# A change to a kernel

A Trainium2 kernel in raw Bass. Each change is traced through the code before it is run; then its result is given, and at the end why.

## The inputs

From the reference program:

~~~python
kernel_name = 'mk_decoder_preln_d2_seqx_r8_1da5e3'
~~~

The reference program's inputs, by name, type and shape:

~~~text
x: float32 [32, 64, 256]
ctx_2048: float32 [32, 64, 256]
L0_attn_wq_codes: float32 [256, 2048]
L0_attn_wq_scales: float32 [8, 2048]
L0_attn_bq: float32 [2048]
L0_attn_wk_codes: float32 [256, 2048]
L0_attn_wk_scales: float32 [8, 2048]
L0_attn_bk: float32 [2048]
L0_attn_wv_codes: float32 [256, 2048]
L0_attn_wv_scales: float32 [8, 2048]
L0_attn_bv: float32 [2048]
L0_attn_wo_codes: float32 [2048, 256]
L0_attn_wo_scales: float32 [64, 256]
L0_attn_bo: float32 [256]
L0_xattn_wq: float32 [256, 2048]
L0_xattn_wk: float32 [256, 512]
L0_xattn_wv: float32 [256, 512]
L0_xattn_wo: float32 [2048, 256]
L0_xattn_wk_ctx: float32 [256, 512]
L0_xattn_wv_ctx: float32 [256, 512]
L0_xattn_q_norm_w: float32 [128]
L0_xattn_k_norm_w: float32 [128]
L0_ffn_w_gate: float32 [256, 1024]
L0_ffn_w_up: float32 [256, 1024]
L0_ffn_w_down: float32 [1024, 256]
L1_attn_Wq: float32 [256, 256]
L1_attn_Wk: float32 [256, 64]
L1_attn_Wv: float32 [256, 64]
L1_attn_Wo: float32 [256, 256]
L1_ffn_gate_weight: float32 [32, 256]
L1_ffn_gate_up_proj: float32 [32, 192, 256]
L1_ffn_down_proj: float32 [32, 256, 96]
L1_ffn_similarity: float32 [32, 32]
~~~

## The kernel

This version passes the check below. Parts that the changes do not touch are left out, as marked.

~~~python
import numpy as np
from contextlib import ExitStack, contextmanager
import concourse.bass as bass
from concourse import mybir
F32 = mybir.dt.float32
F16 = mybir.dt.float16
I32 = mybir.dt.int32
BF16 = mybir.dt.bfloat16
ALU = mybir.AluOpType
ACT = mybir.ActivationFunctionType
AX = mybir.AxisListType
P = 128
B, S, D = 32, 64, 256
TOKENS = B * S
KD = D // P
TILES = TOKENS // P
SUBS = 4
STEPS = TILES // SUBS
TOK = SUBS * P
# ... lines 20 to 22 left out
        self.sem = core.sem(name)
# ... lines 24 to 33 left out
CHUNK = 1024
class Region:
    def __init__(self, core, at):
        self.arena, (self.next, self.end) = core.arena, at
    def take(self, shape, dt):
# ... lines 39 to 49 left out
        return view[0:shape[0]]
class Core:
    def __init__(self, nc, ctx, ins, out):
        self.nc, self.ctx, self.ins, self.out = nc, ctx, ins, out
# ... lines 54 to 57 left out
        self.x = base.take([P, TILES, D], F32)
        self.staging = base.take([P, 2, CHUNK], F32)
        self.ident = base.take([P, P], F32)
        self.headmask = base.take([P, 8], F32)
        self.stats = base.take([P, TILES, 6], F32)
        self.meanvar = base.take([P, TILES, 2], F32)
        self.rstd = base.take([P, TILES, 1], F32)
        self.root = base.take([P, 3, TILES], F32)
        self.s_staged = [self.sem("staged0"), self.sem("staged1")]
        self.s_split = self.sem("split")
        self.own = self.sem("split_hi")
        self.passed = self.sem("passed")
    def sem(self, name):
        handle = self.nc.alloc_semaphore(name)
        self.sems.append(handle)
        return handle
    @contextmanager
    def stage(self):
        kept, self.sems = self.sems, []
        yield
# ... lines 78 to 85 stand in the diff
        if j >= 2:
            sp.wait_ge(core.s_split, j - 1)
        core.nc.sync.dma_start(core.staging[0:src.shape[0], j % 2, 0:src.shape[1]], src).then_inc(core.s_staged[j % 2], 16)
def split_weights(core, pool, jobs, first, own):
    nc = core.nc
    for j, (src, hi, lo) in enumerate(jobs, first):
        raw = core.staging[0:src.shape[0], j % 2, 0:src.shape[1]]
        pool.wait_ge(core.s_staged[j % 2], 16 * (j // 2 + 1))
        nc.gpsimd.tensor_copy(hi, raw).then_inc(own, 1)
        pool.wait_ge(own, j + 1)
        nc.gpsimd.tensor_tensor(lo, raw, hi, ALU.subtract).then_inc(core.s_split, 1)
        pool.wait_ge(core.s_split, j + 1)
RSQRT_STEPS = 12
def rsqrt(core, dve, tally, i, k, var, eps, out, tmp):
    nc = core.nc
    v, t, u = (tmp[:, j, 0:out.shape[1]] for j in range(3))
    def step(instruction):
# ... lines 103 to 107 left out
    step(nc.vector.tensor_scalar(v, var, eps, None, ALU.add))
    step(nc.vector.tensor_scalar(t.bitcast(I32), v.bitcast(I32), 1, None, ALU.logical_shift_right))
    step(nc.vector.tensor_scalar(out.bitcast(I32), t.bitcast(I32), -1.0, float(0x5F3759DF), ALU.mult, ALU.add))
    for _ in range(3):
        step(nc.vector.scalar_tensor_tensor(out=t, in0=out, scalar=-0.5, in1=v, op0=ALU.mult, op1=ALU.mult))
        step(nc.vector.tensor_tensor(u, t, out, ALU.mult))
        step(nc.vector.scalar_tensor_tensor(out=out, in0=u, scalar=1.5, in1=out, op0=ALU.add, op1=ALU.mult))
# ... lines 115 to 117 left out
def settle(core, dve, name):
    nc = core.nc
    settled = Tally(core, name + "_settled", 0)
    for t in range(TILES):
        nc.vector.bn_aggr(core.meanvar[:, t, :], core.stats[:, t, :]).then_inc(settled.sem, 1)
    rsqrt(core, dve, settled, 0, TILES, core.meanvar[:, :, 1], LN_EPS, core.rstd[:, :, 0], core.root)
def normalise(core, dve, out, tile):
    return core.nc.vector.tensor_scalar(out, core.x[:, tile, :], core.meanvar[:, tile, 0:1], core.rstd[:, tile, :],
                                        ALU.subtract, ALU.mult)
# ... lines 127 to 150 left out
ATTN_PER_GROUP = 3 * KD + 1
# ... lines 152 to 169 left out
def attn_stage(core, w, jobs=(), first=0):
# ... lines 171 to 176 left out
    xnorm = sb([P, SUBS, D])
# ... lines 178 to 188 left out
    sem = lambda name: core.sem("attn_" + name)
    x_in = [sem(f"x_in{j}") for j in range(STEPS)]
# ... lines 191 to 193 left out
    s_normed, s_turned, s_hi, s_lo, s_biased = (sem(c) for c in ("normed", "x_turned", "x_hi", "x_lo", "biased"))
    q_ready, k_ready, v_ready, q_kept, k_kept, v_hi, v_lo = (sem(c) for c in ("q_ready", "k_ready", "v_ready", "q_kept", "k_kept", "v_hi", "v_lo"))
    scored, maxed, shifted, exped, summed, inverse, probs = (sem(c) for c in ("scored", "maxed", "shifted", "exped", "summed", "inverse", "probs"))
    turned, pT_hi, pT_lo, mixed, o_hi, o_lo, projected, added = (sem(c) for c in ("probs_turned", "pT_hi", "pT_lo", "mixed", "o_hi", "o_lo", "projected", "added"))
    s_stats, s_meaned = sem("stats"), sem("meaned")
# ... lines 199 to 211 left out
    with nc.Block() as block:
        @block.sync
        def _(sp):
            for j, (src, sc, dst) in enumerate(raw):
                if j >= ATTN_RAWS:
                    sp.wait_ge(s_made, j - ATTN_RAWS + 1)
                to, ts = (q[:, j % ATTN_RAWS, 0:int(np.prod(src.shape[1:]))] for q in (codes, scales))
                if len(src.shape) == 3:
                    to, ts = (q.rearrange("p (t d) -> p t d", d=D) for q in (to, ts))
                sp.dma_start(to, src).then_inc(s_raw[j % ATTN_RAWS], 16)
                for b in range(P // ATTN_BLOCK):
                    sp.dma_start(ts[b * ATTN_BLOCK:(b + 1) * ATTN_BLOCK], sc[b].partition_broadcast(ATTN_BLOCK)).then_inc(s_raw[j % ATTN_RAWS], 16)
            stage_weights(core, sp, jobs, first)
        @block.tensor
        def _(pe):
# ... lines 227 to 314 left out
        def _(act):
# ... lines 316 to 365 left out
        def _(dve):
# ... lines 367 to 373 left out
            def stats(tiles):
# ... lines 375 to 448 left out
        def _(pool):
            def make(j):
                src, sc, dst = raw[j]
                pool.wait_ge(s_raw[j % ATTN_RAWS], 80 * (j // ATTN_RAWS + 1))
                a, b = (q[:, j % ATTN_RAWS, 0:int(np.prod(src.shape[1:]))] for q in (codes, scales))
                if len(src.shape) == 3:
                    a, b = (q.rearrange("p (t d) -> p t d", d=D) for q in (a, b))
                nc.gpsimd.tensor_tensor(dst, a, b, ALU.mult).then_inc(s_made, 1)
            for j in range(ATTN_PER_GROUP):
                make(j)
            done, later = ATTN_PER_GROUP, 0
            for n in range(1, ATTN_UNITS + 1):
                u = n - 1
                for j in range(done, min(len(raw), done + 2)):
                    make(j)
                    done += 1
                pool.wait_ge(inverse, u + 1)
                after(pool, turned, u - 1)
                nc.gpsimd.tensor_tensor(prob[:, u % 2], e[:, u % 2], spread(inv[:, u % 2, :], S), ALU.mult).then_inc(probs, 1)
                if LATE <= u < LATE + TILES:
                    pool.wait_ge(s_normed, u - LATE + 1)
                    pool.wait_ge(s_small, ATTN_SMALL)
                    nc.gpsimd.tensor_tensor(core.x[:, u - LATE, :], core.x[:, u - LATE, :], bo, ALU.add).then_inc(s_biased, 1)
                if u >= ATTN_HEADS + LATE and later < len(jobs):
                    split_weights(core, pool, jobs[later:later + 1], first + later, core.own)
                    later += 1
            assert later == len(jobs) and done == len(raw)
# ... lines 476 to 481 left out
CROSS_TURNS = 2 + CROSS_KVH
# ... lines 483 to 485 left out
class CrossWeights:
# ... lines 487 to 490 left out
    def jobs(self, core):
# ... lines 492 to 500 left out
def cross_stage(core, w, jobs=(), first=0):
# ... lines 502 to 508 left out
    x_lo = tally("x_lo", SUBS)
# ... lines 510 to 518 left out
    turned, turn_kept = tally("turned", SUBS * CROSS_TURNS), tally("turn_kept", SUBS * CROSS_TURNS)
# ... lines 520 to 531 left out
    with ExitStack() as own:
# ... lines 533 to 536 left out
        xnorm = sb("xnorm", [P, 2, D], F32)
# ... lines 538 to 555 left out
        block = own.enter_context(nc.Block())
# ... lines 557 to 568 left out
        def _(sp):
            for n, name in enumerate(("cos", "sin", "L0_xattn_q_norm_w", "L0_xattn_k_norm_w")):
                sp.dma_start(raw[:, n, :], core.ins[name]).then_inc(s_const, 16)
            sp.dma_start(maskf[:, :], core.ins["mask"]).then_inc(s_const, 16)
            stage_weights(core, sp, jobs, first)
        @block.tensor
        def _(pe):
# ... lines 576 to 586 left out
            def body(i, alive):
                for t in range(CROSS_UNITS):
# ... lines 589 to 596 left out
                    if alive(k):
                        src = cT if g % 2 == 0 else xT
# ... lines 599 to 658 left out
        def _(act):
# ... lines 660 to 720 left out
        def _(dve):
# ... lines 722 to 734 left out
            def body(i, alive):
                for t in range(CROSS_UNITS):
# ... lines 737 to 743 left out
                    if alive(k) and g == 0:
                        dve.wait_ge(x_hi.sem, x_hi.at(i, s + 1))
                        nc.vector.tensor_tensor(xT[1][:, s % 2], ps[:, TQ[s % 2], 0:D].rearrange("p (c q) -> p c q", c=KD),
                                                xT[0][:, s % 2], ALU.subtract).then_inc(x_lo.sem, 1)
                    k, s, g = unit(t, L_PROJ)
                    if alive(k):
                        for u in made_at(g):
# ... lines 751 to 753 left out
                            dve.wait_ge(turned.sem, turned.at(i, CROSS_TURNS * (s - 2) + u + 1))
# ... lines 755 to 763 left out
                    if alive(k):
# ... lines 765 to 769 left out
                        nc.vector.tensor_tensor(shift[:, k % 2], sc, spread(top[:, k % 2, :], CROSS_KEYS), ALU.subtract).then_inc(shifted.sem, 1)
# ... lines 771 to 783 left out
                    if alive(k):
                        dve.wait_ge(o_hi.sem, o_hi.at(i, k + 1))
                        nc.vector.tensor_tensor(oT[1][:, k % 2].rearrange("p r (b q) -> p b r q", b=2),
                                                ps[:, O, :].rearrange("p (b r q) -> p b r q", b=2, r=CROSS_REP),
                                                oT[0][:, k % 2].rearrange("p r (b q) -> p b r q", b=2), ALU.subtract).then_inc(o_lo.sem, 1)
# ... lines 789 to 804 left out
        def _(pool):
# ... lines 806 to 811 left out
            for i in range(STEPS + 1):
                alive = (lambda k: k >= 0) if i == 0 else (lambda k: k < 0) if i == STEPS else (lambda k: True)
                for t in range(CROSS_UNITS):
                    k, s, g = unit(t, L_SCALE)
                    if alive(k):
                        if g == 0:
                            pool.wait_ge(rooted.sem, rooted.at(i, RSQRT_STEPS * (s + 1)))
                        for u in turns_at(g):
# ... lines 820 to 822 left out
                            nc.gpsimd.tensor_tensor(a4, a4, spread(rms[:, s % 2, u * CROSS_KVH:(u + 1) * CROSS_KVH], CROSS_HD), ALU.mult).then_inc(scaled.sem, 1)
                    k, s, g = unit(t, L_PROB)
                    if alive(k):
                        pool.wait_ge(inverse.sem, inverse.at(i, k + 1))
                        pool.wait_ge(p_turned.sem, p_turned.at(i, k - 1))
                        nc.gpsimd.tensor_tensor(prob[:, k % 2], e[:, k % 2], spread(inv[:, k % 2, :], CROSS_KEYS), ALU.mult).then_inc(probs.sem, 1)
# ... lines 829 to 842 left out
                    if alive(k) and g == 0:
                        tile = i * SUBS + s
                        src = cRaw[:, s % 2]
# ... lines 846 to 848 left out
                        nc.gpsimd.tensor_copy(cT[0][:, s % 2], src).then_inc(c_hi.sem, 1)
                        pool.wait_ge(c_hi.sem, c_hi.at(i, s + 1))
                        nc.gpsimd.tensor_tensor(cT[1][:, s % 2], src, cT[0][:, s % 2], ALU.subtract).then_inc(c_lo.sem, 1)
                        if tile + 2 < TILES:
                            pool.wait_ge(c_lo.sem, c_lo.at(i, s + 1))
                            load_context(tile + 2)
                    if i < STEPS:
                        a, b = (len(jobs) * (i * CROSS_UNITS + t + c) // (STEPS * CROSS_UNITS) for c in (0, 1))
                        split_weights(core, pool, jobs[a:b], first + a, core.own)
FFN_FF = 1024
FFN_FFT = FFN_FF // P
FFN_MEMBERS = 4
FFN_UNITS = STEPS * FFN_FFT
FFN_SETS = FFN_UNITS // FFN_MEMBERS
FFN_LAG = 9
class FfnWeights:
    def __init__(self, region):
        self.gate = [region.take([P, KD, FFN_FF], F16) for p in range(2)]
        self.up = [region.take([P, KD, FFN_FF], F16) for p in range(2)]
        self.down = [region.take([P, FFN_FFT, D], F16) for p in range(2)]
    def jobs(self, core):
        out = []
        for name, w in (("L0_ffn_w_gate", self.gate), ("L0_ffn_w_up", self.up)):
            for k in range(KD):
                out += chunks(core.ins[name][k * P:(k + 1) * P, :], [q[:, k, :] for q in w])
# ... lines 874 to 880 stand in the diff
    sb = lambda shape, dt=F32: region.take(shape, dt)
    xnorm = sb([P, SUBS, D])
    xT = [sb([P, 2, KD, TOK], F16) for p in range(2)]
    silu = sb([P, 2, TOK])
    h = sb([P, 2, FFN_MEMBERS, TOK])
    mag = sb([P, 2, FFN_MEMBERS, TOK])
    beats = sb([P, 3, 2, TOK], F16)
    wins = sb([P, 2, 2, TOK], F16)
# ... lines 889 to 927 stand in the diff
            def gated(k):
                dve.wait_ge(s_silu, k + 1)
                dve.wait_ge(s_up, k + 1)
                if k >= 2 * FFN_MEMBERS:
                    dve.wait_ge(s_hi, k - 2 * FFN_MEMBERS + 1)
                    dve.wait_ge(s_lo, k - 2 * FFN_MEMBERS + 1)
                nc.vector.tensor_tensor(h[:, k // FFN_MEMBERS % 2, k % FFN_MEMBERS], ps[:, U[k % 2], :], silu[:, k % 2], ALU.mult).then_inc(s_h, 1)
            def compare_pairs(g):
                m = mag[:, g % 2]
                dve.wait_ge(s_mag, FFN_MEMBERS * (g + 1))
                nc.vector.tensor_tensor(beats[:, 0], m[:, 0:4:2], m[:, 1:4:2], ALU.is_ge).then_inc(s_beats, 1)
                dve.wait_ge(s_kept, FFN_MEMBERS * g)
# ... lines 940 to 949 left out
            def vote(g):
# ... lines 951 to 953 left out
                nc.vector.tensor_tensor(votes[:, 1], w0[:, 1], b0[:, 0], ALU.subtract).then_inc(s_votes, 1)
                nc.vector.tensor_tensor(votes[:, 2], b0[:, 1], w1[:, 0], ALU.subtract).then_inc(s_votes, 1)
                nc.vector.tensor_tensor(votes[:, 3], b0[:, 1], w1[:, 1], ALU.add).then_inc(s_votes, 1)
            def keep(g):
                dve.wait_ge(s_votes, VOTES * (g + 1))
                dve.wait_ge(s_mag, FFN_MEMBERS * (g + 1))
                for f, (least, op) in enumerate(((2.0, ALU.is_ge), (1.0, ALU.is_ge), (0.0, ALU.is_ge), (1.0, ALU.is_le))):
                    hv = h[:, g % 2, f]
                    nc.vector.scalar_tensor_tensor(out=hv, in0=votes[:, f], scalar=least, in1=hv, op0=op, op1=ALU.mult).then_inc(s_kept, 1)
            def add(j):
                dve.wait_ge(s_down, FFN_FFT * (j + 1))
# ... lines 965 to 970 stand in the diff
                g, f = e // FFN_MEMBERS, e % FFN_MEMBERS
                j, u = (e - FFN_LAG) // FFN_FFT - 1, (e - FFN_LAG) % FFN_FFT
                if j >= 0 and u == 0:
                    add(j)
                if e <= FFN_UNITS:
# ... lines 976 to 978 left out
                if 0 <= g - 1 < FFN_SETS:
                    if f == 1:
                        compare_pairs(g - 1)
                    if f == 2:
# ... lines 983 to 990 stand in the diff
        @block.tensor
        def _(pe):
            def turn(j, c):
                pe.wait_ge(s_normed, SUBS * (j + 1))
                pe.wait_ge(s_xlo, KD * j + c)
                for s in range(SUBS):
                    last = nc.tensor.transpose(ps[:, R, s * P:(s + 1) * P], xnorm[:, s, c * P:(c + 1) * P], core.ident)
                last.then_inc(s_turned, 1)
            for c in range(KD):
                turn(0, c)
            for e in range(FFN_UNITS + FFN_LAG):
                if e < FFN_UNITS:
                    j, u = e // FFN_FFT, e % FFN_FFT
                    if u == 0:
                        pe.wait_ge(s_xlo, KD * (j + 1))
                    cols = slice(u * P, (u + 1) * P)
                    for bank, ww, ready, free in ((G[e % 2], w.gate, s_gate, s_silu), (U[e % 2], w.up, s_up, s_h)):
                        if e >= 2:
                            pe.wait_ge(free, e - 1)
# ... lines 1010 to 1016 stand in the diff
                    j, u = d // FFN_FFT, d % FFN_FFT
                    pe.wait_ge(s_lo, d + 1)
                    if u == 0:
                        pe.wait_ge(s_added, SUBS * j)
                    for s in range(SUBS):
                        last = product(nc, ps[:, ACC[s // 2], s % 2 * D:(s % 2 + 1) * D], [q[:, d % FFN_MEMBERS, s * P:(s + 1) * P] for q in hT],
                                       [q[:, u, :] for q in w.down], u == 0 and s % 2 == 0, u == FFN_FFT - 1, group=False)
                    last.then_inc(s_down, 1)
        @block.scalar
        def _(act):
            def x_hi(j, c):
                act.wait_ge(s_turned, KD * j + c + 1)
                if j >= 2:
                    act.wait_ge(s_up, FFN_FFT * (j - 1))
                nc.scalar.activation(xT[0][:, j % 2, c], ps[:, R, :], ACT.Copy).then_inc(s_xhi, 1)
            for c in range(KD):
                x_hi(0, c)
            for e in range(FFN_UNITS + FFN_LAG):
                if 1 <= e <= FFN_UNITS:
                    k = e - 1
                    g = k // FFN_MEMBERS
                    act.wait_ge(s_h, k + 1)
                    if g >= 2:
                        act.wait_ge(s_beats, BEATS * (g - 1))
                    nc.scalar.activation(mag[:, g % 2, k % FFN_MEMBERS], h[:, g % 2, k % FFN_MEMBERS], ACT.Abs).then_inc(s_mag, 1)
                k = e - FFN_LAG + 1
                if 0 <= k < FFN_UNITS:
                    act.wait_ge(s_kept, k + 1)
                    if k >= FFN_MEMBERS:
                        act.wait_ge(s_down, k - FFN_MEMBERS + 1)
                    nc.scalar.activation(hT[0][:, k % FFN_MEMBERS], h[:, k // FFN_MEMBERS % 2, k % FFN_MEMBERS], ACT.Copy).then_inc(s_hi, 1)
                if e < FFN_UNITS:
                    act.wait_ge(s_gate, e + 1)
# ... lines 1050 to 1056 stand in the diff
CH_SLOTS = TILES * CH_SETS
CH_HALVES = CH_SLOTS // CH_HALF
CH_HEADS = CH_SETS * CH_RGS
CH_KEYROWS = 3 * CH_CH
CH_ROWS = 32
# ... lines 1062 to 1065 left out
class ChannelKeys:
    def __init__(self, core):
        self.rows = Region(core, AT_CHANNEL_K).take([P, CH_RING, CH_SETS, D], F16)
        self.split = core.nc.dram_tensor("ch_keys", (TILES, CH_HEADS, CH_KEYROWS, D), F16, kind="Internal").ap()
    def store(self, sp, tile, hi, lo, sem):
        for r, part in enumerate((hi, hi, lo)):
            sp.dma_start(self.split[tile, :, r * CH_CH:(r + 1) * CH_CH, :], part).then_inc(sem, 16)
    def load(self, sp, tile, sem):
        for g in range(CH_RGS):
# ... lines 1075 to 1081 stand in the diff
    region = Region(core, (AT_CHANNEL_K[1], AT_CHANNEL[1]))
    sb = lambda shape, dt=F32: region.take(shape, dt)
    qp = sb([P, CH_RING, CH_SETS, D], F16)
    xnorm = sb([P, D])
    xs = sb([P, 2, 2, D], F16)
# ... lines 1087 to 1094 left out
    od = nc.dram_tensor("ch_out", (TILES, CH_RGS, 2, 32, D), F32, kind="Internal").ap()
    rd = nc.dram_tensor("ch_inverse", (TILES, CH_HEADS, D), F32, kind="Internal").ap()
    sem = lambda name: core.sem("ch_" + name)
    pair = lambda name: [sem(name + "0"), sem(name + "1")]
    q_in, k_in, v_in, m_in, o_out, o_in, t_in, i_out = (pair(c) for c in ("q_in", "k_in", "v_in", "m_in", "o_out", "o_in", "t_in", "i_out"))
    s_norm, s_hi, s_lo, s_vset, s_ones, s_zero = (sem(c) for c in ("norm", "hi", "lo", "vset", "ones", "zero"))
# ... lines 1101 to 1112 left out
    with nc.Block() as block:
        @block.sync
        def _(sp):
            cols = core.ins["ctxT"].rearrange("(k p) n -> p k n", p=P)
            def load_q(tile, parts):
                sp.wait_ge(s_lo, tile + 1)
                if tile >= CH_RING:
                    sp.wait_ge(s_scoredT, 2 * CH_SETS * (tile - CH_RING + 1))
                for n in parts:
                    p, ch = n // CH_CH, n % CH_CH
                    sp.dma_start(qp[n:P:32, tile % CH_RING], xs[ch:P:CH_CH, tile % 2, p % 2]).then_inc(q_in[tile % 2], 16)
            def load_v(tile):
                if tile >= 2:
                    sp.wait_ge(s_vset, 2 * CH_HALF * (tile - 1))
                sp.dma_start(vraw[:, tile % 2], cols[:, :, tile * P:(tile + 1) * P]).then_inc(v_in[tile % 2], 16)
# ... lines 1128 to 1141 left out
                sp.wait_ge(s_inverse, tile + 1)
                sp.dma_start(rd[tile].rearrange("h (q d) -> (h q) d", q=CH_CH), part[:, tile % 2]).then_inc(i_out[tile % 2], 16)
            def load_out(tile):
                sp.wait_ge(i_out[tile % 2], 16 * (tile // 2 + 1))
                if tile >= 2:
# ... lines 1147 to 1152 stand in the diff
                load_q(tile, range(CH_KEYROWS))
            load_v(1)
# ... lines 1155 to 1160 stand in the diff
                    sp.wait_ge(s_scoredT, 2 * CH_SETS * max(0, n + 2 - CH_RING + 1))
                    keys.load(sp, n + 2, k_in[n % 2])
                if 0 <= n - 2 < TILES:
                    load_total(n - 2)
                if n + 2 < TILES:
# ... lines 1166 to 1171 stand in the diff
                    load_q(n + 2, range(5, 9))
                if 0 <= n - 2 < TILES:
# ... lines 1174 to 1182 stand in the diff
                tile, set8 = t // CH_SETS, t % CH_SETS
                user = (a_first, a_second)[pair](t)
                for n in range(2):
                    g = 2 * pair + n
                    rows = slice(32 * g, 32 * g + CH_ROWS - 1)
# ... lines 1188 to 1246 left out
        def _(act):
            for b in range(CH_SLOTS + CH_HALF):
                for g in range(CH_RGS):
                    if b < CH_SLOTS:
                        act.wait_ge(s_scoredT, 2 * b + g // 2 + 1)
                        if g == 0 and b >= 3:
                            act.wait_ge(s_mixed, b - 2)
                        n = b * CH_RGS + g
                        nc.scalar.activation(pT[:, b % 3, g], ps[:, T[n % len(T)], :].rearrange("p (u t) -> p u t", u=KD), ACT.Exp,
                                             scale=CH_SCALE).then_inc(s_exped, 1)
                    half = (b - 1) // CH_HALF - 1
                    if g == 1 and (b - 1) % CH_HALF == 0 and 0 <= half < CH_HALVES:
                        act.wait_ge(s_mixed, CH_HALF * (half + 1))
                        if half >= 2:
                            act.wait_ge(o_out[half % 2], 16 * (half // 2))
                        nc.scalar.activation(osb[:, half % 2], ps[:, O, 0:D], ACT.Copy).then_inc(s_okept, 1)
        @block.vector
        def _(dve):
            settle(core, dve, "ch")
            dve.drain().then_inc(s_ones, 1)
# ... lines 1267 to 1279 left out
            for t in range(CH_SLOTS + 1):
                if t < CH_SLOTS:
                    top(a_first(t), t, 0)
                if t % CH_HALF == 0 and t > 0:
# ... lines 1284 to 1288 left out
                    nc.vector.tensor_scalar(mT[:, half % 2], ps[0:32, bank(user), 0:P], -1.0, None, ALU.mult).then_inc(s_maxed, 1)
# ... lines 1290 to 1300 left out
        @block.gpsimd
        def _(pool):
# ... lines 1303 to 1305 left out
            def norm(tile):
                if tile >= 2:
                    pool.wait_ge(q_in[tile % 2], 16 * CH_KEYROWS * (tile // 2))
                if tile >= 1:
                    pool.wait_ge(s_lo, tile)
                nc.gpsimd.tensor_scalar(xnorm, core.x[:, tile, :], core.meanvar[:, tile, 0:1], core.rstd[:, tile, :],
                                        ALU.subtract, ALU.mult).then_inc(s_norm, 1)
                pool.wait_ge(s_norm, tile + 1)
                nc.gpsimd.tensor_copy(xs[:, tile % 2, 0], xnorm).then_inc(s_hi, 1)
                pool.wait_ge(s_hi, tile + 1)
                nc.gpsimd.tensor_tensor(xs[:, tile % 2, 1], xnorm, xs[:, tile % 2, 0], ALU.subtract).then_inc(s_lo, 1)
            def set_v(half):
# ... lines 1318 to 1321 left out
                src = vraw[:, tile % 2].rearrange("p u (g f j c) -> p u g f j c", g=CH_RGS, f=2, c=CH_CH)
                for j in range(CH_HALF):
                    nc.gpsimd.tensor_copy(vz[:, hf, :, :, j, CH_CH * j:CH_CH * (j + 1)], src[:, :, :, hf, j, :]).then_inc(s_vset, 1)
            def finish(tile):
                pool.wait_ge(o_in[tile % 2], 32 * (tile // 2 + 1))
                o, x = oo[:, tile % 2], core.x[:, tile, :]
# ... lines 1328 to 1333 stand in the diff
                last = nc.gpsimd.memset(vz[:, :, :, :, j, 16 + j], 1.0)
            last.then_inc(s_ones, 1)
# ... lines 1336 to 1347 stand in the diff
ALIBI_SCALE = 0.25
ALIBI_KV = ALIBI_KVH * ALIBI_HD
class AlibiWeights:
    def __init__(self, region):
# ... lines 1352 to 1355 left out
    def jobs(self, core):
        out = []
        for name, w in (("L1_attn_Wq", self.q), ("L1_attn_Wk", self.k), ("L1_attn_Wv", self.v), ("L1_attn_Wo", self.out)):
            for k in range(KD):
                out += chunks(core.ins[name][k * P:(k + 1) * P, :], [q[:, k, :] for q in w])
        return out
def alibi_stage(core, w, keys):
# ... lines 1363 to 1365 left out
    normed, x_lo = tally("normed", SUBS), tally("x_lo", SUBS)
# ... lines 1367 to 1383 left out
    xnorm = sb("xnorm", [P, 2, D], F32)
# ... lines 1385 to 1397 left out
    with nc.Block() as block:
        @block.sync
        def _(sp):
            sp.dma_start(bias, core.ins["alibi"]).then_inc(s_const, 16)
            rows = core.ins["ctx_2048"].rearrange("(n p) d -> n p d", p=P)
            for n in range(TILES + 1):
                if n < TILES:
                    if n >= 2:
                        sp.wait_ge(c_lo, n - 1)
                    sp.dma_start(craw[:, n % 2], rows[n]).then_inc(c_in[n % 2], 16)
                if n >= 1:
                    sp.wait_ge(c_lo, n)
                    keys.store(sp, n - 1, chi[:, (n - 1) % 2], clo[:, (n - 1) % 2], c_out[(n - 1) % 2])
            for c in c_out:
                sp.wait_ge(c, 48 * TILES // 2)
            sp.wait_ge(s_ones, 1)
            for n in range(CH_KEYS_AHEAD):
                keys.load(sp, n, k_in)
            sp.wait_ge(k_in, 16 * CH_RGS * CH_KEYS_AHEAD)
        @block.tensor
        def _(pe):
            credit(pe, xn_turned, q_ready, k_ready, v_ready, scored, p_turned, mixed, projected)
            def body(i, alive):
                for t in range(ALIBI_UNITS):
# ... lines 1422 to 1429 left out
                    if alive(k) and a == 0:
                        pe.wait_ge(normed.sem, normed.at(i, s + 1))
                        pe.wait_ge(x_lo.sem, x_lo.at(i, s))
# ... lines 1433 to 1436 left out
                    if alive(k) and a == 0:
                        x = [q[:, s % 2] for q in xT]
                        pe.wait_ge(x_lo.sem, x_lo.at(i, s + 1))
# ... lines 1440 to 1482 left out
        def _(act):
# ... lines 1484 to 1526 left out
        def _(dve):
# ... lines 1528 to 1533 left out
            def body(i, alive):
                for t in range(ALIBI_UNITS):
                    k, s, a = unit(t, 0)
                    if alive(k) and a == 0:
                        dve.wait_ge(xn_turned.sem, xn_turned.at(i, s - 1))
                        normalise(core, dve, xnorm[:, s % 2, :], i * SUBS + s).then_inc(normed.sem, 1)
                    k, s, a = unit(t, L_SCORE)
                    if alive(k):
# ... lines 1542 to 1544 left out
                        nc.vector.scalar_tensor_tensor(out=lg.rearrange("p (r g) k -> p r (g k)", r=2), in0=ps[:, SC, :].rearrange("p (r n) -> p r n", r=2),
                                                       scalar=ALIBI_SCALE, in1=bias.rearrange("p g k -> p (g k)").unsqueeze(1).broadcast_to([P, 2, ALIBI_KVH * S]),
                                                       op0=ALU.mult, op1=ALU.add).then_inc(biased.sem, 1)
# ... lines 1548 to 1550 left out
                        nc.vector.tensor_tensor(lg, lg, spread(top[:, k % 2, :], S), ALU.subtract).then_inc(shifted.sem, 1)
                    k, s, a = unit(t, L_TURN)
                    if alive(k) and a == 0:
                        dve.wait_ge(x_hi.sem, x_hi.at(i, s + 1))
                        nc.vector.tensor_tensor(xT[1][:, s % 2], ps[:, LNB, 0:D].rearrange("p (c q) -> p c q", c=KD),
                                                xT[0][:, s % 2], ALU.subtract).then_inc(x_lo.sem, 1)
# ... lines 1557 to 1564 left out
                    if alive(k):
                        dve.wait_ge(o_hi.sem, o_hi.at(i, k + 1))
                        nc.vector.tensor_tensor(oT[1][:, s % 2, a, :], ps[:, O, 0:P], oT[0][:, s % 2, a, :], ALU.subtract).then_inc(o_lo.sem, 1)
# ... lines 1568 to 1575 left out
        @block.gpsimd
        def _(pool):
            credit(pool, probs)
            nc.gpsimd.memset(keys.rows, 1.0).then_inc(s_ones, 1)
            def split_context(n):
                pool.wait_ge(c_in[n % 2], 16 * (n // 2 + 1))
                if n >= 2:
                    pool.wait_ge(c_out[n % 2], 48 * (n // 2))
                nc.gpsimd.tensor_copy(chi[:, n % 2], craw[:, n % 2]).then_inc(c_hi, 1)
                pool.wait_ge(c_hi, n + 1)
                nc.gpsimd.tensor_tensor(clo[:, n % 2], craw[:, n % 2], chi[:, n % 2], ALU.subtract).then_inc(c_lo, 1)
            for i in range(STEPS + 1):
                alive = (lambda k: k >= 0) if i == 0 else (lambda k: k < 0) if i == STEPS else (lambda k: True)
                for t in range(ALIBI_UNITS):
                    k, s, a = unit(t, L_PROB)
                    if alive(k):
                        pool.wait_ge(inverse.sem, inverse.at(i, k + 1))
                        pool.wait_ge(p_turned.sem, p_turned.at(i, k - 1))
                        nc.gpsimd.tensor_tensor(prob[:, k % 2], e[:, k % 2], spread(inv[:, k % 2, :], S), ALU.mult).then_inc(probs.sem, 1)
                    if t % 2 and i < STEPS:
                        split_context(i * SUBS + t // 2)
MOE_EXPERTS, MOE_TOPK, MOE_PRIMARY, MOE_FF = 32, 8, 4, 96
MOE_SECOND = MOE_TOPK - MOE_PRIMARY
MOE_UNITS = MOE_EXPERTS * MOE_FF // P
MOE_ALL = STEPS * MOE_UNITS
MOE_THRESHOLD = 0.5
MOE_AHEAD = 15
# ... lines 1603 to 1608 stand in the diff
        self.down = [region.take([P, MOE_UNITS, D], F16) for p in range(2)]
# ... lines 1610 to 1618 stand in the diff
    for n in range(MOE_ALL + 2):
        ready = min(n, MOE_ALL)
        take = 0 if n < MOE_AHEAD else min(2, ready - done)
        backs.append(list(range(done, done + take)))
        done += take
# ... lines 1624 to 1626 left out
def moe_stage(core, w):
# ... lines 1628 to 1630 left out
    sb = lambda shape, dt=F32: region.take(shape, dt)
    xnorm = sb([P, SUBS, D])
# ... lines 1633 to 1660 left out
    hT = [sb([P, 4, TOK], F16) for p in range(2)]
    sem = lambda name: core.sem("moe_" + name)
    s_const, s_out, s_setup = sem("const"), sem("out"), sem("setup")
    s_normed, s_turned, s_xhi, s_xlo = (sem(c) for c in ("normed", "turned", "xhi", "xlo"))
# ... lines 1665 to 1667 left out
    s_gate, s_up, s_silu, s_gated = (sem(c) for c in ("gate", "up", "silu", "gated"))
    s_weighed, s_hi, s_lo, s_down, s_added = (sem(c) for c in ("weighed", "hi", "lo", "down", "added"))
    backs = moe_schedule()
    def route_steps(n):
        out = []
        for j in range(STEPS):
            first = (-3, MOE_ROUTE_FIRST)[j] if j < 2 else (j - 1) * MOE_UNITS + MOE_ROUTE_AT
# ... lines 1675 to 1677 left out
    with nc.Block() as block:
        @block.sync
        def _(sp):
            sp.dma_start(router_raw, core.ins["L1_ffn_gate_weight"].rearrange("(k p) e -> p k e", p=P)).then_inc(s_const, 16)
            sp.dma_start(iota, core.ins["iota"]).then_inc(s_const, 16)
            sp.wait_ge(s_setup, 1)
            for m in range(MOE_SECOND):
                r = slice(m * MOE_EXPERTS, (m + 1) * MOE_EXPERTS)
                sp.dma_start(simdiag[r, r], core.ins["L1_ffn_similarity"]).then_inc(s_const, 16)
            out = core.out.rearrange("(t p) d -> p t d", p=P)
            def store(j):
                sp.wait_ge(s_added, SUBS * (j + 1))
                sp.dma_start(out[:, j * SUBS:(j + 1) * SUBS, :], core.x[:, j * SUBS:(j + 1) * SUBS, :]).then_inc(s_out, 16)
            for b in range(MOE_ALL):
                j, ee = b // MOE_UNITS, b % MOE_UNITS
                if ee == 0:
                    sp.wait_ge(s_cwkept, j + 1)
                    sp.dma_start(cw_rows[j], cwT).then_inc(s_cwout, 16)
                    sp.wait_ge(s_cwout, 16 * (j + 1))
                if b >= MOE_SPREAD:
                    sp.wait_ge(s_weighed, b - MOE_SPREAD + 1)
                first = ee * P // MOE_FF
                cut = (first + 1) * MOE_FF - ee * P
                sp.dma_start(spread_cw[0:cut, b % MOE_SPREAD], cw_rows[j, first].partition_broadcast(cut)).then_inc(s_cw[b % MOE_SPREAD], 16)
                sp.dma_start(spread_cw[cut:P, b % MOE_SPREAD], cw_rows[j, first + 1].partition_broadcast(P - cut)).then_inc(s_cw[b % MOE_SPREAD], 16)
                if j > 0 and ee == MOE_SPREAD - 1:
                    store(j - 1)
            store(STEPS - 1)
            sp.wait_ge(s_out, 16 * STEPS)
        @block.tensor
        def _(pe):
            def route(j, t):
                if t in (1, 2):
                    c = t - 1
                    pe.wait_ge(s_normed, SUBS * (j + 1))
                    pe.wait_ge(s_xlo, KD * j + c)
# ... lines 1714 to 1716 left out
                    last.then_inc(s_turned, 1)
                if t == 4:
                    pe.wait_ge(s_setup, 6)
                    pe.wait_ge(s_xlo, KD * (j + 1))
# ... lines 1721 to 1746 left out
            def down(b):
                j, ee = b // MOE_UNITS, b % MOE_UNITS
                pe.wait_ge(s_lo, b + 1)
# ... lines 1750 to 1778 left out
        def _(act):
# ... lines 1780 to 1820 left out
        def _(dve):
# ... lines 1822 to 1824 left out
            def step(instruction):
# ... lines 1826 to 1829 left out
            def set_up():
# ... lines 1831 to 1836 left out
                nc.vector.tensor_tensor(simdiag, simdiag, unit_diag, ALU.mult).then_inc(s_setup, 1)
# ... lines 1838 to 1885 left out
            def route(j, t):
                if t == 0:
                    dve.wait_ge(s_turned, KD * j)
                    for s in range(SUBS):
                        normalise(core, dve, xnorm[:, s, :], j * SUBS + s).then_inc(s_normed, 1)
                if t in (1, 2):
                    c = t - 1
                    dve.wait_ge(s_xhi, KD * j + c + 1)
                    nc.vector.tensor_tensor(xT[1][:, j % 2, c, :], ps[:, R, :], xT[0][:, j % 2, c, :], ALU.subtract).then_inc(s_xlo, 1)
# ... lines 1895 to 1917 left out
            def gated(n):
                dve.wait_ge(s_silu, n + 1)
                dve.wait_ge(s_up, n + 1)
                if n >= MOE_HELD:
                    dve.wait_ge(s_hi, n - MOE_HELD + 1)
                    dve.wait_ge(s_lo, n - MOE_HELD + 1)
                nc.vector.tensor_tensor(h[:, n % MOE_HELD, :], ps[:, U[n % 2], :], silu[:, n % 2, :], ALU.mult).then_inc(s_gated, 1)
            def weigh(b):
# ... lines 1926 to 1928 left out
                nc.vector.tensor_tensor(hv, spread_cw[:, b % MOE_SPREAD], hv, ALU.mult).then_inc(s_weighed, 1)
            def lo(b):
                dve.wait_ge(s_hi, b + 1)
                nc.vector.tensor_tensor(hT[1][:, b % 4, :], h[:, b % MOE_HELD, :], hT[0][:, b % 4, :], ALU.subtract).then_inc(s_lo, 1)
            def add(j):
                dve.wait_ge(s_down, MOE_UNITS * (j + 1))
# ... lines 1935 to 1954 left out
def build(nc, ins, out):
    with ExitStack() as ctx:
        core = Core(nc, ctx, ins, out)
# ... lines 1958 to 1960 left out
        ffn, alibi = FfnWeights(ffn_region), AlibiWeights(ffn_region)
        moe = MoeWeights(Region(core, AT_MOE_W))
        keys = ChannelKeys(core)
        later = [cross.jobs(core), ffn.jobs(core) + alibi.jobs(core), moe.jobs(core)]
        first = [sum(len(j) for j in later[:n]) for n in range(3)]
        with core.stage():
            attn_stage(core, attn, later[0], first[0])
# ... lines 1968 to 1978 stand in the diff
    half = CROSS_HD // 2
    inv = (1.0 / 10000.0 ** (np.arange(0, CROSS_HD, 2, dtype=np.float32) / CROSS_HD)).astype(np.float32)
    angle = np.outer(np.arange(S, dtype=np.float32), inv).astype(np.float32)
    angle = np.concatenate([angle, angle], -1)
# ... lines 1983 to 2002 left out
def kernel(**inputs):
# ... lines 2004 to 2027 left out
    ins = {name: nc.dram_tensor(f"in_{name}", arrays[f"in_{name}"].shape, mybir.dt.from_np(arrays[f"in_{name}"].dtype),
# ... lines 2029 to 2033 left out
~~~

## The check

Each version is built for the chip and then run in the instruction-level simulator with its race detector on. The run must end, and the outputs must be finite and agree with the reference within bounds. A version can fail by a data race, a semaphore race, a deadlock, NaN or inf, wrong values, a read of memory that it has not written, or a refusal by the build. The simulator fills memory that was never written with NaN and refuses most reads of bytes that still belong to an earlier tile. The race detector takes semaphore waits and drains, with what follows from them, as order. Queue order serves between TensorE's matmuls and transposes, except in the row-tile case below; on another engine it does not order a compute instruction's write after an earlier compute instruction's read, whatever the distance. It also counts as data races, when nothing orders them, two engines on one PSUM bank and 32-partition quadrant, reads included; two matmuls from different row tiles of one tiling mode into one bank and quadrant; and two Pool instructions in which different Q7 cores both read or both write the same 16 partitions, the cores being counted from each operand's start partition. A wait on an engine's compute instruction covers its earlier compute instructions. Most reads of SBUF or PSUM bytes last written under another tensor's name are refused, padding included.

## Change 1, to the kernel above

~~~diff
--- before.py
+++ after.py
@@ -78,8 +78,8 @@
         self.nc.clear_and_free_semaphores(self.sems)
         self.sems = kept
         self.nc.all_engine_barrier()
-def chunks(src, parts):
-    step = min(CHUNK, src.shape[1])
+def chunks(src, parts, most=CHUNK):
+    step = min(most, src.shape[1])
     return [(src[:, c:c + step], *(p[:, c:c + step] for p in parts)) for c in range(0, src.shape[1], step)]
 def stage_weights(core, sp, jobs, first):
     for j, (src, hi, lo) in enumerate(jobs, first):
@@ -874,7 +874,7 @@
         for t in range(FFN_FFT):
             out += chunks(core.ins["L0_ffn_w_down"][t * P:(t + 1) * P, :], [q[:, t, :] for q in self.down])
         return out
-def ffn_stage(core, w, jobs=(), first=0):
+def ffn_stage(core, w):
     nc, ps = core.nc, core.ps
     G, U, ACC, R = (0, 1), (2, 3), (4, 5), 6
     region = Region(core, AT_FFN)
@@ -889,39 +889,26 @@
     votes = beats[:, 1:3].rearrange("p a b n -> p (a b) n")
     hT = [sb([P, FFN_MEMBERS, TOK], F16) for p in range(2)]
     sem = lambda name: core.sem("ffn_" + name)
-    s_settled, s_normed, s_turned, s_xhi, s_xlo = (sem(c) for c in ("stats", "normed", "turned", "xhi", "xlo"))
+    s_normed, s_turned, s_xhi, s_xlo = (sem(c) for c in ("normed", "turned", "xhi", "xlo"))
     s_gate, s_up, s_silu, s_h, s_mag = (sem(c) for c in ("gate", "up", "silu", "h", "mag"))
     s_beats, s_votes, s_kept, s_hi, s_lo, s_down, s_added = (sem(c) for c in ("beats", "votes", "kept", "hi", "lo", "down", "added"))
     BEATS, VOTES = 4, 7
     with nc.Block() as block:
-        @block.sync
-        def _(sp):
-            stage_weights(core, sp, jobs, first)
         @block.gpsimd
         def _(pool):
-            def norm(j):
-                pool.wait_ge(s_turned, KD * j)
-                for s in range(SUBS):
-                    tile = j * SUBS + s
-                    nc.gpsimd.tensor_scalar(xnorm[:, s, :], core.x[:, tile, :], core.meanvar[:, tile, 0:1], core.rstd[:, tile, :],
-                                            ALU.subtract, ALU.mult).then_inc(s_normed, 1)
-            pool.wait_ge(s_settled, 1)
-            norm(0)
-            for e in range(FFN_UNITS + FFN_LAG):
-                if e % FFN_FFT == 0 and e // FFN_FFT + 1 < STEPS:
-                    norm(e // FFN_FFT + 1)
-                k = e - FFN_LAG + 1
-                if 0 <= k < FFN_UNITS:
-                    pool.wait_ge(s_hi, k + 1)
-                    nc.gpsimd.tensor_tensor(hT[1][:, k % FFN_MEMBERS], h[:, k // FFN_MEMBERS % 2, k % FFN_MEMBERS], hT[0][:, k % FFN_MEMBERS],
-                                            ALU.subtract).then_inc(s_lo, 1)
-                if e < FFN_UNITS:
-                    a, b = (len(jobs) * n // FFN_UNITS for n in (e, e + 1))
-                    split_weights(core, pool, jobs[a:b], first + a, core.own)
+            for k in range(FFN_UNITS):
+                pool.wait_ge(s_hi, k + 1)
+                if k >= FFN_MEMBERS:
+                    pool.wait_ge(s_down, k - FFN_MEMBERS + 1)
+                nc.gpsimd.tensor_tensor(hT[1][:, k % FFN_MEMBERS], h[:, k // FFN_MEMBERS % 2, k % FFN_MEMBERS], hT[0][:, k % FFN_MEMBERS],
+                                        ALU.subtract).then_inc(s_lo, 1)
         @block.vector
         def _(dve):
             settle(core, dve, "ffn")
-            dve.drain().then_inc(s_settled, 1)
+            def norm(j, subs):
+                dve.wait_ge(s_turned, KD * j)
+                for s in subs:
+                    normalise(core, dve, xnorm[:, s, :], j * SUBS + s).then_inc(s_normed, 1)
             def x_lo(j, c):
                 dve.wait_ge(s_xhi, KD * j + c + 1)
                 nc.vector.tensor_tensor(xT[1][:, j % 2, c], ps[:, R, :], xT[0][:, j % 2, c], ALU.subtract).then_inc(s_xlo, 1)
@@ -965,6 +952,7 @@
                 for s in range(SUBS):
                     tile = core.x[:, j * SUBS + s, :]
                     nc.vector.tensor_tensor(tile, ps[:, ACC[s // 2], s % 2 * D:(s % 2 + 1) * D], tile, ALU.add).then_inc(s_added, 1)
+            norm(0, range(SUBS))
             for c in range(KD):
                 x_lo(0, c)
             for e in range(1, FFN_UNITS + FFN_LAG + 4):
@@ -983,8 +971,10 @@
                         compare_rest(g - 1)
                     if f == 3:
                         vote(g - 1)
-                if e < FFN_UNITS and e % FFN_FFT in (3, 5) and e // FFN_FFT + 1 < STEPS:
-                    x_lo(e // FFN_FFT + 1, e % FFN_FFT // 2 - 1)
+                if e < FFN_UNITS and e % FFN_FFT in (1, 2) and e // FFN_FFT + 1 < STEPS:
+                    norm(e // FFN_FFT + 1, range(2 * (e % FFN_FFT) - 2, 2 * (e % FFN_FFT)))
+                if e < FFN_UNITS and e % FFN_FFT in (4, 6) and e // FFN_FFT + 1 < STEPS:
+                    x_lo(e // FFN_FFT + 1, e % FFN_FFT // 2 - 2)
                 if j >= 0 and u < SUBS:
                     dve.wait_ge(s_added, j * SUBS + u + 1)
                     measure(core, dve, j * SUBS + u)
@@ -1010,7 +1000,7 @@
                         for k in range(KD):
                             last = product(nc, ps[:, bank, :], [q[:, k, cols] for q in ww], [q[:, j % 2, k, :] for q in xT], k == 0, k == KD - 1)
                         last.then_inc(ready, 1)
-                    if u in (2, 4) and j + 1 < STEPS:
+                    if u in (3, 5) and j + 1 < STEPS:
                         turn(j + 1, u // 2 - 1)
                 d = e - FFN_LAG
                 if d >= 0:
@@ -1050,7 +1040,7 @@
                     if e >= 2:
                         act.wait_ge(s_h, e - 1)
                     nc.scalar.activation(silu[:, e % 2], ps[:, G[e % 2], :], ACT.Silu).then_inc(s_silu, 1)
-                    if e % FFN_FFT in (2, 4) and e // FFN_FFT + 1 < STEPS:
+                    if e % FFN_FFT in (3, 5) and e // FFN_FFT + 1 < STEPS:
                         x_hi(e // FFN_FFT + 1, e % FFN_FFT // 2 - 1)
 CH_CH = 4
 CH_SETS, CH_RGS, CH_HALF = 8, 4, 4
@@ -1075,7 +1065,7 @@
             src = self.split[tile, g * CH_SETS:(g + 1) * CH_SETS].rearrange("s r d -> r s d")
             sp.dma_start(self.rows[32 * g:32 * g + CH_KEYROWS, tile % CH_RING], src).then_inc(sem, 16)
 CH_KEYS_AHEAD = 2
-def channel_stage(core, keys):
+def channel_stage(core, keys, jobs=(), first=0):
     nc, ps = core.nc, core.ps
     A, T, O = (0, 2), (4, 5, 6), 7
     kp = keys.rows
@@ -1147,6 +1137,9 @@
                     sp.wait_ge(s_finished, tile - 1)
                 sp.dma_start(oo[:, tile % 2], od[tile, :, :, 0:16, :].rearrange("c g r d -> (c g) r d")).then_inc(o_in[tile % 2], 16)
                 sp.dma_start(inv[:, tile % 2], rd[tile].unsqueeze(1).broadcast_to([CH_HEADS, CH_CH, D])).then_inc(o_in[tile % 2], 16)
+            def stage(half):
+                if 0 <= half < len(jobs):
+                    stage_weights(core, sp, jobs[half:half + 1], first + half)
             load_v(0)
             sp.wait_ge(s_zero, 1)
             for tile in range(2):
@@ -1155,6 +1148,7 @@
             for n in range(TILES + 3):
                 if 0 <= 2 * n - 1 < CH_HALVES:
                     load_max(2 * n - 1)
+                stage(2 * n - 1)
                 if 0 <= 2 * n - 3 < CH_HALVES:
                     store_out(2 * n - 3)
                 if CH_KEYS_AHEAD <= n + 2 < TILES:
@@ -1166,6 +1160,7 @@
                     load_q(n + 2, range(5))
                 if 2 * n < CH_HALVES:
                     load_max(2 * n)
+                stage(2 * n)
                 if 0 <= 2 * n - 2 < CH_HALVES:
                     store_out(2 * n - 2)
                 if n + 2 < TILES:
@@ -1174,9 +1169,10 @@
                     store_inverse(n - 2)
                 if n + 2 < TILES:
                     load_q(n + 2, range(9, CH_KEYROWS))
-                    load_v(n + 2)
                 if 0 <= n - 2 < TILES:
                     load_out(n - 2)
+                if n + 2 < TILES:
+                    load_v(n + 2)
         @block.tensor
         def _(pe):
             def scores(t, pair, u):
@@ -1328,6 +1324,8 @@
                 nc.gpsimd.tensor_tensor(o, o, inv[:, tile % 2], ALU.mult).then_inc(s_divided, 1)
                 pool.wait_ge(s_divided, tile + 1)
                 nc.gpsimd.tensor_tensor(x, x, o, ALU.add).then_inc(s_finished, 1)
+            def split(half):
+                split_weights(core, pool, jobs[half:half + 1], first + half, core.own)
             for tile in range(2):
                 norm(tile)
             for j in range(CH_HALF):
@@ -1336,12 +1334,16 @@
             for tile in range(TILES + 3):
                 if tile + 2 < TILES:
                     norm(tile + 2)
+                if 0 <= 2 * tile - 1 < len(jobs):
+                    split(2 * tile - 1)
                 if tile < TILES:
                     set_v(2 * tile)
+                if 2 * tile < len(jobs):
+                    split(2 * tile)
+                if 0 <= tile - 2 < TILES:
+                    finish(tile - 2)
                 if tile < TILES:
                     set_v(2 * tile + 1)
-                if 0 <= tile - 2 < TILES:
-                    finish(tile - 2)
 ALIBI_HEADS, ALIBI_KVH, ALIBI_HD = 16, 4, 16
 ALIBI_PAIRS = 2
 ALIBI_UNITS = SUBS * ALIBI_PAIRS
@@ -1603,6 +1605,7 @@
 MOE_HELD = 18
 MOE_ROUTE_FIRST, MOE_ROUTE_AT = 11, 6
 MOE_SPREAD = 4
+MOE_CHUNK = 768
 class MoeWeights:
     def __init__(self, region):
         self.up = [region.take([P, KD, MOE_UNITS * 2 * P], F16) for p in range(2)]
@@ -1610,9 +1613,9 @@
     def jobs(self, core):
         out = []
         for k in range(KD):
-            out += chunks(core.ins["L1_ffn_gate_up_proj"][k * P:(k + 1) * P, :], [q[:, k, :] for q in self.up])
+            out += chunks(core.ins["L1_ffn_gate_up_proj"][k * P:(k + 1) * P, :], [q[:, k, :] for q in self.up], MOE_CHUNK)
         src = core.ins["L1_ffn_down_proj"].rearrange("f u d -> f (u d)")
-        out += chunks(src, [q.rearrange("f u d -> f (u d)") for q in self.down])
+        out += chunks(src, [q.rearrange("f u d -> f (u d)") for q in self.down], MOE_CHUNK)
         return out
 def moe_schedule():
     backs, done = [], 0
@@ -1968,11 +1971,11 @@
         with core.stage():
             cross_stage(core, cross, later[1], first[1])
         with core.stage():
-            ffn_stage(core, ffn, later[2], first[2])
+            ffn_stage(core, ffn)
         with core.stage():
             alibi_stage(core, alibi, keys)
         with core.stage():
-            channel_stage(core, keys)
+            channel_stage(core, keys, later[2], first[2])
         with core.stage():
             moe_stage(core, moe)
 def constants():
~~~

### Trace

1. Hunks in order.
- `chunks` gains `most=CHUNK`.
- `ffn_stage` loses `jobs` and `first`, its sync block, Pool `norm`, the Pool splitting and `s_settled`.
- Pool in ffn keeps only the `hT[1]` subtract, and adds a wait on `s_down`.
- DVE gains `norm(j, subs)`, writing `xnorm` and incrementing `s_normed`.
- DVE calls `norm` at e%8 in (1, 2). `x_lo` moves from (3, 5) to (4, 6), PE `turn` from u in (2, 4) to (3, 5), and ACT `x_hi` likewise.
- `channel_stage` takes jobs: sync stages them and Pool splits them. `load_v` now follows `load_out`, and `finish` now precedes the second `set_v`.
- `MOE_CHUNK = 768`; `build` passes `later[2]` to channel.

2. Job count and shapes. MOE_UNITS = 32*96/128 = 24, so each weight row has 24*256 = 6144 columns. 6144/768 = 8 chunks, twice for `up` and once for `down`, giving 24 jobs. CH_SLOTS = 16*8 = 128 and CH_HALVES = 32. Sync calls `stage(2n-1)` and `stage(2n)` for n = 0..18, so halves 0..23 appear once each, the last at n = 12. Pool calls `split(2*tile-1)` and `split(2*tile)` under `< len(jobs)`: 0, then 1, 2, and at tile 12 half 23 only. Both sides handle the same 24. A 768-wide chunk fits `staging` of 1024.

3. Staging semaphores. In `stage_weights`, j = first + half waits `s_split >= j-1`, meaning job j-2 was split. Pool waits `16 * (j // 2 + 1)` on the matching parity. These handles are created with `Core`, outside `stage()`, and the skipped ffn and alibi stages leave them untouched, so `first[2]` continues the count. The two DMAs on one parity are separated by the split between them, so no partial counts mix. Each Pool split waits on `own` and `s_split`, so hi is complete before lo reads it.

4. Where the MoE weights live. Would writing `AT_MOE_W` during channel hit channel buffers? Earlier those bytes were filled in ffn and had to survive alibi and channel until moe, so they cannot overlap. The barrier after the stage, and Pool's last `s_split` wait, put the writes before moe's reads.

5. FFN `norm` inputs. Could `normalise` read `core.rstd` before the last rsqrt write lands, now that the drain is gone? The Trainium skill says the Vector pipeline flush does not make a same-engine read-after-write safe. The instruction given to `step(...)` is issued before `step` runs, and its tally counts each one; its body, lines 103 to 107, is left out. rsqrt's own steps form a read-after-write chain on v, t, out, so the helper has to order each with its successor. Whether the last one is also waited is not printed, but the same helper closes all twelve. The drain fed `s_settled`, whose only printed waiter was Pool, which has been removed. This remains a small residue.

6. FFN `norm` buffers. `norm(j)` waits `s_turned >= 2*j`: all transposes of groups 0..j-1 have read `xnorm`. At e = 1, `norm(1, range(0, 2))` needs 2, provided by `turn(0, 0)` and `turn(0, 1)`; e = 2 does `range(2, 4)`. At e = 17, `norm(3, ...)` needs 6, reached through PE u = 5 of group 1, e = 13. PE waits `s_normed >= SUBS*(j+1)`, i.e. 8 for group 1. The later `add(j)` overwrites x tiles that `normalise` read on the same engine; it waits `s_down`, from PE matmuls which follow PE's `s_normed` wait, so that write-after-read is ordered.

7. FFN turn chain, e = 3..8. PE at e = 3 issues gate/up, waiting `s_silu >= 2` and `s_h >= 2`, then `turn(1, 3//2-1 = 0)` with normed 8 from DVE e = 2. ACT at e = 3 runs `x_hi(1, 0)`; DVE at e = 4 runs `x_lo(1, 4//2-2 = 0)`. PE at e = 5 runs `turn(1, 1)`, waiting `s_xlo >= 3`, which includes that x_lo. ACT 5 and DVE 6 finish, making `s_xlo` 4, and PE at e = 8 waits for 4. Bank R passes PE to ACT to DVE with a wait at each step, so no collision. DVE 4 needs ACT 3, which needs DVE only up to `gated(2)` at e = 3 and, in later groups, keeps and `s_beats` comparisons made earlier. The reuse of `xT[0][:, j % 2]` is held by `s_up >= 8*(j-1)`. The last group, e = 24 on, has no next and is skipped by `< STEPS`.

8. FFN Pool. The new wait `s_down >= k-3` equals ACT's condition for hT[0], and `s_hi >= k+1` follows it already, so it cannot add a cycle. `s_lo` still counts one per k for PE and `gated`. A Block without a sync function leaves that queue empty.

9. Channel: does moving `finish` ahead form a cycle? Pool at tile n: norm(n+2), split(2n-1), set_v(2n), split(2n), finish(n-2), set_v(2n+1). Sync at n: load_max(2n-1), stage(2n-1), store_out(2n-3), ..., load_max(2n), stage(2n), store_out(2n-2), store_inverse(n-2), load_out(n-2), load_v(n+2). `load_v(n+2)` waits `s_vset >= 8*(n+1)`, which includes set_v(2n+1), itself behind finish(n-2), which needs load_out(n-2). In the old order of sync this would have been a cycle; load_out now comes first. So that pair closes.

10. Channel: can anything before load_out(n-2) need set_v(2n+1)? Mixing half 2n+1 uses maxima brought by load_max(2n+1), which sync issues only at n+1. So no earlier sync entry of iteration n can depend on that mixing. By the same reasoning, split(2n-1) delaying set_v(2n) is harmless: stage(2n-1) sits before load_max(2n).

11. Channel: stage waits. stage(2n) needs split(2n-2), in Pool tile n-1 after set_v(2n-2). That set_v reuses a two-deep `vz` half and so needs mixing of half 2n-4. Store order shows mixing of h needs at most load_max(h+2), here 2n-2, issued at n-1. stage(2n-1) needs split(2n-3), which precedes set_v(2n-2). First trip: n = 0 stages 0 without split dependence on itself, Pool does set_v(0), split(0), set_v(1), and load_v(2) then sees 8. Middle, n = 5: load_v(7) waits 48, halves 0..11, and finish(3) needs load_out(3), already issued in that iteration. End, n = 16: finish(14), load_out(14), no load_v. The waits inside set_v are in left-out lines 1318 to 1321; the ring depth is taken from `hf`.

12. Channel data. `load_v` DMA is still held by `s_vset`, so vraw is not overwritten early. `finish` writes x tile n-2, which norm read behind `s_norm`. Every Pool operand here starts at partition 0, so Q7 cores stay on their own partitions.

13. Weighing. No fault is certain on any schedule. The riskiest new access is DVE `normalise` reading `core.rstd` without the drain; `step(...)` in rsqrt closes it as far as printed. The next is the channel queue order, closed by `load_out` preceding `load_v`. The forecast is a pass, with a deadlock in channel as the likeliest alternative.

Verdict before the run: it passes the check (chance of passing: 84 in 100).

### Result

The version passed the check. It also gave the right result on a Trainium2 chip.

## Why change 1 passed

A near version deadlocked:

~~~text
DeadlockException: Deadlock detected!
simulate(): machine quiescent with 10 timeline(s) still parked — deadlock:
  Core 0: SP waits for PL, PL waits for SP.
  The program has branches, so an instruction said to be still to come may never run.
  Core 0: SP is stuck at I-16827 (DMACopy, kernel.py:1117): ch_vset (Sem124) is 20 and must be >= 24. PL I-23426 (TensorCopy, kernel.py:1319) would add 1, but comes 3 instructions after I-23421, where PL is stuck; 107 more instructions would add to it.
[cut]
~~~

From that version to this one:

~~~diff
--- before.py
+++ after.py
@@ -1170,7 +1170,8 @@
                 if n + 2 < TILES:
                     load_q(n + 2, range(9, CH_KEYROWS))
-                    load_v(n + 2)
                 if 0 <= n - 2 < TILES:
                     load_out(n - 2)
+                if n + 2 < TILES:
+                    load_v(n + 2)
         @block.tensor
         def _(pe):
~~~

The order most easily broken is in `channel_stage`. Pool's tile n now runs `finish(n-2)` before `set_v(2n+1)`. `finish` waits for `o_in`, which `load_out(n-2)` raises. `load_v(n+2)` waits for `s_vset` to reach 8*(n+1), which includes the four increments of `set_v(2n+1)`. So sync must issue `load_out(n-2)` before `load_v(n+2)`. This version does, with `load_v(n + 2)` moved below `load_out(n - 2)`.

The near version kept `load_v` first and stopped at n = 2. There `load_v(4)` needs 8*3 = 24. Pool had done `set_v(0)` to `set_v(4)`, 5*4 = 20, the value in the message. `set_v(5)` would add the missing 4, but it stands behind the instruction where Pool is stuck. That is likely `finish(0)`, waiting for the `load_out(0)` queued behind `load_v(4)`; the printed part of the message names neither Pool's semaphore nor that call, but on that trip the repair moves only `load_out(0)` ahead of `load_v(4)`. The 107 further increments fit: 128 in all, less 20 done and the one named.

The rule comes from the code's two queues and the message: SP and PL each wait for work that stands behind the other's wait.

The trace in hindsight. The forecast was right. Step 9 decided it: it named the cycle of the old sync order and the line that removes it, and the near version's run confirms both. Recounted: 24 jobs, the 8*(n+1) wait, and 48 for `load_v(7)` all hold. Step 5 rested on the unseen body of `step`, and step 11 on left-out lines for the depth of `vz` and on an inference from the sync order that mixing half h needs at most `load_max(h+2)`. The pass in simulator and on chip settles that neither doubt stopped this version; it does not show the unseen lines.

To carry over. When a change moves a consumer ahead of a producer on one engine's queue, list what each wait there needs and check that the DMA queue feeding it issues the consumer's load before any DMA that waits on the now later producer.
